# A change to a kernel

A Trainium2 kernel in Tile for eight cores. Each change is traced through the code before it is run; then its result is given, and at the end why.

## The inputs

From the reference program:

~~~python
kernel_name = 'mk_prb_d1_jaxref_r4_9e46e3'
_drawn_inputs = setup_float32
def setup_float32(seed: int=0):
    np.random.seed(seed)
    _w = jnp.asarray
    def _L0_attn_setup():
        import jax, jax.numpy as jnp
        import numpy as np
        B, T, D, H = (2, 512, 256, 16)
        key = jax.random.key(0)
        k0, k1, k2, k3 = jax.random.split(key, 4)
        s = 0.02
        return {'x': jax.random.normal(k0, (B, T, D), dtype=jnp.float32), 'Wqkv': jax.random.normal(k1, (3 * D, D), dtype=jnp.float32) * s, 'Wout': jax.random.normal(k2, (D, D), dtype=jnp.float32) * s, 'bout': jax.random.normal(k3, (D,), dtype=jnp.float32) * s}
    _L0_attn_in = _L0_attn_setup()
    def _L0_ffn_setup():
        import jax, jax.numpy as jnp
        import numpy as np
        BLOCK = 16
        _GRID = jnp.array([0.0, 0.5, 1.0, 1.5, 2.0, 3.0, 4.0, 6.0], dtype=jnp.float32)
        _MID = jnp.array([0.25, 0.75, 1.25, 1.75, 2.5, 3.5, 5.0], dtype=jnp.float32)
        def fp4_quant_dequant(x):
            shape = x.shape
            xb = x.reshape(shape[:-1] + (shape[-1] // BLOCK, BLOCK))
            scale = jnp.max(jnp.abs(xb), axis=-1, keepdims=True) / 6.0
            scale = jnp.maximum(scale, jnp.float32(1e-12))
            xn = xb / scale
            idx = jnp.searchsorted(_MID, jnp.abs(xn))
            q = _GRID[idx] * jnp.sign(xn) * scale
            return q.reshape(shape)
        def fp4_linear(x, w):
            xq = fp4_quant_dequant(x)
            wq = fp4_quant_dequant(w)
            return jnp.einsum('bsk,nk->bsn', xq, wq)
        key = jax.random.key(0)
        k1, k2, k3, k4 = jax.random.split(key, 4)
        H, I = (256, 704)
        x = jax.random.normal(k1, (4, 1024, H), dtype=jnp.float32)
        w_gate = jax.random.normal(k2, (I, H), dtype=jnp.float32) * 0.02
        w_up = jax.random.normal(k3, (I, H), dtype=jnp.float32) * 0.02
        w_down = jax.random.normal(k4, (H, I), dtype=jnp.float32) * 0.02
        return {'x': x, 'w_gate': w_gate, 'w_up': w_up, 'w_down': w_down}
    _L0_ffn_in = _L0_ffn_setup()
    _d = {'L0_attn_x': _L0_attn_in['x'], 'L0_attn_Wqkv': _L0_attn_in['Wqkv'], 'L0_attn_Wout': _L0_attn_in['Wout'], 'L0_attn_bout': _L0_attn_in['bout'], 'L0_ffn_w_gate': _L0_ffn_in['w_gate'], 'L0_ffn_w_up': _L0_ffn_in['w_up'], 'L0_ffn_w_down': _L0_ffn_in['w_down']}
    _x0 = _d['L0_attn_x']
    _d['L0_attn_x'] = jax.random.normal(jax.random.fold_in(jax.random.key(0), 1), (4, 2048, 256), dtype=_x0.dtype)
    del _x0
    return _d
def setup_float32(seed=0):
    import zlib
    import numpy as np
    out = dict(_drawn_inputs(seed))
    spreads = {}
    factors = {'L0_attn_Wqkv': 8.0,
     'L0_attn_Wout': 8.0,
     'L0_attn_bout': 62.08,
     'L0_ffn_w_gate': 8.0,
     'L0_ffn_w_up': 8.0,
     'L0_ffn_w_down': 8.0}
    for name, (base, spread) in spreads.items():
        noise = np.random.default_rng([zlib.crc32(name.encode()), seed]).standard_normal(out[name].shape)
        drawn = base * np.exp(spread * noise) if base else spread * noise
        out[name] = jnp.asarray(drawn.astype(out[name].dtype))
    for name, factor in factors.items():
        out[name] = (out[name] * factor).astype(out[name].dtype)
    return out
def setup_inputs():
    return {k: jnp.asarray(v).astype(jnp.bfloat16) for k, v in setup_float32(0).items()}
~~~

## The kernel

This version passes the check below. Parts that the changes do not touch are left out, as marked.

~~~python
import concourse.bass as bass
import concourse.tile as tile
from concourse import mybir
F32 = mybir.dt.float32
BF16 = mybir.dt.bfloat16
F16 = mybir.dt.float16
I32 = mybir.dt.int32
ACT = mybir.ActivationFunctionType
ALU = mybir.AluOpType
AX = mybir.AxisListType
ENG = mybir.EngineType
BIG = -1.0e30
ONES = 65536.0
EPS = 2.0**-84
FLOOR = 2.0**-100
TWO22 = 2.0**22
SIXTH = (1.0 / 6.0) * (1.0 + 2.0**-20)
def input_shard_spec():
    eight = ("core_a", "core_b", "hbm")
    return {
        "L0_attn_x": (("core_a", "core_b"), None, None),
        "L0_ffn_w_gate": (eight, None),
        "L0_ffn_w_up": (eight, None),
        "L0_ffn_w_down": (eight, None),
    }
def _pieces(qlo, qhi, in_order):
    pcs = []
    for m in range(qhi // 64):
        qs = max(qlo, 64 * m)
        pcs.append((m, qs, qhi - qs, 64 * m >= qlo))
    units, rest = [], list(pcs)
    while rest:
        u = [rest.pop(0)]
        left = 512 - u[0][2]
        while True:
            fit = [p for p in rest if p[2] <= left]
            if not fit:
                break
            p = max(fit, key=lambda z: z[2])
            rest.remove(p)
            u.append(p)
            left -= p[2]
        units.append(u)
    if in_order:
        units.sort(key=lambda u: max(p[0] for p in u))
    return units
def kernel(tc, ins, outs):
    nc = tc.nc
    with (
        tc.sbuf_pool(name="const", bufs=1) as const,
        tc.sbuf_pool(name="work", bufs=2) as work,
        tc.sbuf_pool(name="ppool", bufs=6) as ppool,
        tc.tile_pool(name="dram", bufs=2, space=bass.MemoryType.DRAM) as dram,
        tc.tile_pool(name="ps_s", bufs=3, space=bass.MemoryType.PSUM) as ps_s,
        tc.tile_pool(name="ps_o", bufs=1, space=bass.MemoryType.PSUM) as ps_o,
        tc.tile_pool(name="ps_m", bufs=1, space=bass.MemoryType.PSUM) as ps_m,
    ):
        with tc.manual_schedule(engines={ENG.PE, ENG.Activation, ENG.DVE, ENG.Pool}):
            _body(tc, nc, ins, outs, const, work, ppool, dram, ps_s, ps_o, ps_m)
def _body(tc, nc, ins, outs, const, work, ppool, dram, ps_s, ps_o, ps_m):
    x = ins["L0_attn_x"]
    wqkv, wout, bout = ins["L0_attn_Wqkv"], ins["L0_attn_Wout"], ins["L0_attn_bout"]
    wg, wu, wd = ins["L0_ffn_w_gate"], ins["L0_ffn_w_up"], ins["L0_ffn_w_down"]
    out = outs[0]
    rsp = nc.sync.partition_id() % 2
    xv = x[0].rearrange("(t p w) d -> w p t d", p=128, w=2)
    xo = const.tile([128, 8, 256], BF16, name="xo")
    xt = work.tile([128, 8, 256], BF16, name="xt", tag="xt", bufs=1)
    own, oth = xv[bass.ds(rsp, 1)], xv[bass.ds(1 - rsp, 1)]
    wqn = work.tile([128, 6, 256], BF16, name="wqn", tag="h", bufs=4)
    won = const.tile([128, 2, 256], BF16, name="won")
    gun = const.tile([88, 2, 256], BF16, name="gun")
    wdn = work.tile([32, 704], BF16, name="wdn", tag="h", bufs=4)
    woT = [const.tile([128, 256], BF16, name=f"woT{c}") for c in range(4)]
# ... lines 75 to 84 left out
    io = const.tile([128, 128], I32, name="io")
    nc.gpsimd.iota(io[:], pattern=[[1, 128]], base=0, channel_multiplier=-1)
    iop = const.tile([128, 1], I32, name="iop")
    nc.gpsimd.iota(iop[:], pattern=[[0, 1]], base=0, channel_multiplier=1)
    iod = const.tile([128, 2, 64], I32, name="iod")
    nc.gpsimd.iota(iod[:], pattern=[[-32, 2], [1, 64]], base=0, channel_multiplier=0)
    zero = const.tile([128, 1], F32, name="zero")
    nc.vector.memset(zero[:], 0.0)
    warm = const.tile([128, 1], F32, name="warm")
    nc.scalar.activation(warm[:], zero[:], ACT.Exp)
    wqT = const.tile([128, 2, 16, 32], BF16, name="wqT")
    wkT = const.tile([128, 2, 16, 32], BF16, name="wkT")
    wvT = const.tile([128, 2, 256], BF16, name="wvT")
    nc.vector.memset(wqT[:], 0.0)
    nc.vector.memset(wkT[:], 0.0)
    neghalf = const.tile([128, 16], F32, name="neghalf")
    nc.vector.memset(neghalf[:], -0.5)
    iof = const.tile([128, 128], F32, name="iof")
    nc.vector.tensor_copy(iof[:], io[:])
    idb = const.tile([128, 128], BF16, name="idb")
    idh = const.tile([128, 128], F16, name="idh")
    nc.vector.tensor_scalar(out=idb[:], in0=iof[:], scalar1=0.0, scalar2=None, op0=ALU.is_equal)
    sel = const.tile([128, 32], BF16, name="sel")
    with nc.allow_low_precision("one-hot sums"):
        nc.vector.tensor_reduce(
            out=sel[:], in_=idb[:].rearrange("p (g j) -> p j g", g=4), axis=AX.X, op=ALU.add
        )
    rowm = const.tile([128, 1], F32, name="rowm")
    nc.vector.tensor_copy(rowm[:], sel[:, 16:17])
    CLS = ((0, 2, 0.0), (2, 8, 20.0), (8, 32, 35.0), (32, 512, 50.0))
    shiftpat = const.tile([128, 512], BF16, name="shiftpat")
    for a, b, c in CLS:
        nc.vector.tensor_scalar(
            out=shiftpat[:, a:b], in0=rowm[:].to_broadcast([128, b - a]), scalar1=-4.0 * c, scalar2=None, op0=ALU.mult
        )
    shift50 = const.tile([128, 1], F32, name="shift50")
    nc.vector.tensor_copy(shift50[:], shiftpat[:, 511:512])
    vA = const.tile([128, 16, 16, 32], BF16, name="vA")
    def masks():
        nc.vector.tensor_scalar(out=iop[:], in0=iop[:], scalar1=31, scalar2=None, op0=ALU.bitwise_and)
        pmod = const.tile([128, 1], F32, name="pmod")
        nc.vector.tensor_copy(pmod[:], iop[:])
        dif = const.tile([128, 2, 64], F32, name="dif")
        nc.vector.tensor_copy(dif[:], iod[:])
        nc.vector.tensor_scalar(out=dif[:], in0=dif[:], scalar1=pmod[:], scalar2=None, op0=ALU.subtract)
        mboth = const.tile([128, 2, 2, 64], BF16, name="mboth")
        for par in range(2):
            nc.vector.tensor_scalar(
                out=mboth[:, par], in0=dif[:], scalar1=float(par), scalar2=BIG, op0=ALU.is_ge, op1=ALU.mult
            )
        nc.vector.tensor_copy(maskk[:, :, 0, :], mboth[:, 1])
        rdv = nc.vector.partition_id() % 2
        nc.vector.tensor_copy(maskk[:, :, 1, :].unsqueeze(1), mboth[:, bass.ds(rdv, 1)])
        nc.vector.tensor_copy(idh[:], idb[:])
    maskk = const.tile([128, 2, 2, 64], BF16, name="maskk")
    mv = const.tile([128, 16, 2], F32, name="mv")
    rstd = const.tile([128, 16], F32, name="rstd")
    ve = const.tile([128, 16], F32, name="ve")
    def src(s):
        return xo[:, s] if s < 8 else xt[:, s - 8]
    nmean = const.tile([128, 16], F32, name="nmean")
    def ln_stats(slots):
        prev = None
        for s in list(slots) + [None]:
            if s is not None:
                st = work.tile([128, 6], F32, name="st", bufs=4)
                nc.vector.bn_stats(out=st[:], in_=src(s))
            if prev:
                nc.vector.bn_aggr(out=mv[:, prev[0]], in_=prev[1][:])
            prev = (s, st)
    def ln_rstd(a, b, step=1):
        sl = slice(a, b, step)
        nc.vector.tensor_scalar(out=ve[:, sl], in0=mv[:, sl, 1], scalar1=1e-5, scalar2=None, op0=ALU.add)
        nc.gpsimd.tensor_tensor(out=rstd[:, sl], in0=ve[:, sl], in1=neghalf[:, sl], op=ALU.pow)
    xnT = work.tile([128, 2, 16, 2, 64], BF16, name="xnT", tag="xnT", bufs=1)
    def ln_apply(s):
        xn = work.tile([128, 256], BF16, name="xn", bufs=4)
        nc.vector.tensor_scalar(
            out=xn[:], in0=src(s), scalar1=mv[:, s, 0:1], scalar2=rstd[:, s : s + 1], op0=ALU.subtract, op1=ALU.mult
        )
        return xn
    def half(dt=F32, shape=None):
        return ps_m.tile(shape or [128, 512], dt, name="m", tag="m")
    def big():
        return ps_s.tile([128, 2, 512], F32, name="s", tag="s")
    def evac(eng, dst, srcap):
        if eng is nc.scalar:
            nc.scalar.activation(dst, srcap, ACT.Identity)
        else:
            nc.vector.tensor_copy(dst, srcap)
    def ln_transpose(banks, slots, xns, eng):
        for i, (s, xn) in enumerate(zip(slots, xns)):
            pt = banks[i // 2].bitcast(BF16).rearrange("p (a k d) -> p a k d", a=4, k=2)[:, i % 2]
            for k in range(2):
                nc.tensor.transpose(pt[:, k], xn[:, k * 128 : (k + 1) * 128], idb[:])
        for i, s in enumerate(slots):
            pt = banks[i // 2].bitcast(BF16).rearrange("p (a k d) -> p a k d", a=4, k=2)[:, i % 2]
            t, par = s % 8, s // 8
            evac(eng, xnT[:, :, 2 * t : 2 * t + 2, par, :], pt.rearrange("p k (m i) -> p k m i", m=2))
# ... lines 184 to 196 left out
    qT = [const.tile([128, 1024], BF16, name=f"qT{c}") for c in range(4)]
    kT = [const.tile([128, 2048], BF16, name=f"kT{c}") for c in range(4)]
    def q_mm(pq, c, g):
        for k in range(2):
            nc.tensor.matmul(
                pq, lhsT=wqT[:, k, 4 * c : 4 * c + 4, :], rhs=xnT[:, k, 8 * g : 8 * g + 8, 0, :],
                start=(k == 0), stop=(k == 1),
            )
    def q_evac(pq, c, g):
        a = 512 * g
        if g:
            nc.vector.tensor_scalar(
                out=qT[c][:, a : a + 512], in0=pq, scalar1=shift50[:], scalar2=None, op0=ALU.add
            )
        else:
            nc.vector.tensor_tensor(out=qT[c][:, 0:512], in0=pq, in1=shiftpat[:], op=ALU.add)
    def k_mm(pk, c, m0, nb):
        for k in range(2):
            nc.tensor.matmul(
                pk, lhsT=wkT[:, k, 4 * c : 4 * c + 4, :], rhs=xnT[:, k, m0 : m0 + nb],
                start=(k == 0), stop=(k == 1),
            )
    def k_evac(pk, c, m0, nb):
        nc.vector.tensor_scalar(
            out=kT[c][:, m0 * 128 : (m0 + nb) * 128], in0=pk, scalar1=rowm[:], scalar2=None, op0=ALU.add
        )
    def k_proj(c, m0, nb):
        pk = half()
        k_mm(pk[:, : nb * 128], c, m0, nb)
        k_evac(pk[:, : nb * 128], c, m0, nb)
    def q_proj(c, g):
        pq = half()
        q_mm(pq[:], c, g)
        q_evac(pq[:], c, g)
    def v_proj(m, n=2, pv=None):
        pv = half()[:] if pv is None else pv
        pv = pv.rearrange("p (m d) -> p m d", m=2)
        for j in range(n):
            for k in range(2):
                nc.tensor.matmul(pv[:, j], lhsT=xnT[:, k, m + j], rhs=wvT[:, k], start=(k == 0), stop=(k == 1))
        nc.vector.tensor_copy(vA[:, m : m + n, :, 0:16], pv[:, :n].rearrange("p m (h d) -> p m h d", h=16))
    oT = [const.tile([128, 1024], BF16, name=f"oT{c}") for c in range(4)]
    def score_offs(unit):
        offs, off = [], 0
        for p in unit:
            offs.append(off)
            off += p[2]
        return offs, off
    def scores(c, unit, offs, ss, heads):
        for (m, q0, w, masked), off in zip(unit, offs):
            for g in heads:
                r = slice(32 * g, 32 * g + 32)
                nc.tensor.matmul(
                    ss[g // 2][:, g % 2, off : off + w], lhsT=kT[c][r, m * 128 : (m + 1) * 128],
                    rhs=qT[c][r, q0 : q0 + w], start=True, stop=not masked, tile_position=(32 * g, 0),
                )
            if masked:
                for hf in range(2):
                    for g in heads:
                        r = slice(32 * g, 32 * g + 32)
                        nc.tensor.matmul(
                            ss[g // 2][:, g % 2, off + 32 * hf : off + 32 * hf + 32], lhsT=maskk[r, hf],
                            rhs=sel[r, :], start=False, stop=(hf == 1), tile_position=(32 * g, 0),
                        )
    def exps(s, tot):
        p = ppool.tile([128, 2, 512], BF16, name="p", tag="p")
        nc.scalar.activation(p[:, :, :tot], s[:, :, :tot], ACT.Exp, scale=0.25)
        return p
    def av(o, c, unit, ps, offs, g0, last):
        for (m, q0, w, masked), off in zip(unit, offs):
            for g in range(4):
                nc.tensor.matmul(
                    o[32 * g : 32 * g + 32, q0 - g0 : q0 - g0 + w], lhsT=vA[:, m, 4 * c + g, :],
                    rhs=ps[g // 2][:, g % 2, off : off + w], start=(m == 0), stop=last and m == unit[-1][0], tile_position=(0, 32 * g),
                )
    two = {}
    def norm_dma(o, c, g0, w, sums):
        n = w // 32
        if w == 512:
            ob = work.tile([128, 512], F32, name="ob", bufs=2)
            rb = work.tile([128, 512], F32, name="rb", bufs=2)
        else:
            if not two:
                two["ob"] = work.tile([128, 4, 256], F32, name="ob2", tag="xt", bufs=1)
                two["rb"] = work.tile([128, 4, 256], F32, name="rb2", tag="xnT", bufs=1)
# ... lines 282 to 284 left out
        lc = work.tile([128, 16], F32, name="lc", bufs=5)
        for g in range(4):
            nc.sync.dma_start(out=lc[32 * g : 32 * g + 32, :n], in_=ob[32 * g + 16 : 32 * g + 17, :w])
        rd = dram.tile([4, 512], F32, name="rd", bufs=5)
        yield t + 4.0, "v"
        rc = work.tile([128, 16], F32, name="rc", bufs=5)
# ... lines 291 to 300 left out
    acc = const.tile([128, 16], F32, name="acc")
    def divide(dst, num, rec, sums):
        if sums is None:
            nc.vector.tensor_tensor(out=dst, in0=num, in1=rec, op=ALU.mult)
        else:
            nc.vector.scalar_tensor_tensor(
                out=dst, in0=num, scalar=EPS, in1=rec, op0=ALU.add, op1=ALU.mult, accum_out=sums
            )
    def norm_now(o, c, g0, w, sums=None):
        oc = work.tile([128, 128], F32, name="oc", bufs=2)
        nc.vector.tensor_copy(oc[:, :w], o[:, :w])
        rh = work.tile([128, 128], F32, name="rh", bufs=2)
        nc.vector.stream_shuffle(rh[:, :w], oc[:, :w], [16] * 32)
        nc.vector.tensor_scalar(out=rh[:, :w], in0=rh[:, :w], scalar1=FLOOR, scalar2=None, op0=ALU.max)
        nc.vector.reciprocal(rh[:, :w], rh[:, :w])
        divide(oT[c][:, g0 : g0 + w], oc[:, :w], rh[:, :w], sums)
    wsh = const.tile([128, 544], BF16, name="wsh")
    wall = const.tile([128, 8, 544], BF16, name="wall")
    resid = const.tile([128, 8, 256], F32, name="resid")
    xqT = const.tile([128, 2, 1024], F16, name="xqT")
    def quantise(dst, srcap, nblk, np_=128):
        n = nblk * 16
        while flight[0] >= 2:
            yield ck.now + 0.5, "v"
        flight[0] += 1
        am = work.tile([128, 64], F32, name="am", bufs=3)
        sb = srcap.rearrange("p (n e) -> p n e", e=16)
        nc.vector.tensor_reduce(out=am[:np_, :nblk], in_=sb, axis=AX.X, op=ALU.max, apply_absolute_value=True)
        sc = work.tile([128, 2, 64], F32, name="sc", bufs=4)
        nc.vector.tensor_scalar(
            out=sc[:np_, 1, :nblk], in0=am[:np_, :nblk], scalar1=SIXTH, scalar2=1e-12, op0=ALU.mult, op1=ALU.max
        )
        nc.vector.reciprocal(sc[:np_, 0, :nblk], sc[:np_, 1, :nblk])
        bc = [sc[:np_, i, :nblk].unsqueeze(2).to_broadcast([np_, nblk, 16]) for i in range(2)]
        v = work.tile([128, 704], F32, name="qv", bufs=3)
        c = work.tile([128, 704], F32, name="qc", bufs=2)
        vv, cc = v[:np_, :n], c[:np_, :n]
        vb = vv.rearrange("p (n e) -> p n e", e=16)
        td = ck.dv(0.3 + n * 0.00105 + nblk * 0.0061)
        nc.gpsimd.tensor_tensor(out=vb, in0=sb, in1=bc[0], op=ALU.mult)
        yield ck.po(n * 0.0021, td) + 0.1, "v"
        nc.vector.tensor_scalar(
            out=cc.bitcast(I32), in0=vv.bitcast(I32), scalar1=0x7FF00000, scalar2=None, op0=ALU.bitwise_and
        )
        nc.vector.tensor_scalar(out=cc, in0=cc, scalar1=1.5, scalar2=TWO22, op0=ALU.max, op1=ALU.mult)
        td = ck.dv(0.13 + n * 0.00105)
        nc.gpsimd.tensor_tensor(out=vv, in0=vv, in1=cc, op=ALU.add)
        nc.gpsimd.tensor_tensor(out=vv, in0=vv, in1=cc, op=ALU.subtract)
        nc.gpsimd.tensor_tensor(out=dst.rearrange("p (n e) -> p n e", e=16), in0=vb, in1=bc[1], op=ALU.mult)
        flight[0] -= 1
        yield ck.po(n * 0.0063, td) + 0.1, "m"
    def w_chain():
# ... lines 353 to 355 left out
        gq = work.tile([88, 2, 256], F16, name="gq", tag="h", bufs=4)
        yield from quantise(gq[:].rearrange("p n k -> p (n k)"), gun[:].rearrange("p n k -> p (n k)"), 32, 88)
        pt = half(F16, [128, 4, 88])
        for k in range(2):
            for j in range(2):
                nc.tensor.transpose(pt[:, 2 * k + j], gq[:, j, k * 128 : (k + 1) * 128], idh[:88, :88])
        nc.vector.tensor_copy(wsh[:, 0:352].bitcast(F16), pt[:].rearrange("p n k -> p (n k)"))
        ck.dv(0.3)
        yield 0, "v"
        dq = const.tile([32, 704], BF16, name="dq")
        yield from quantise(dq[:], wdn[:], 44, 32)
        pt = half(BF16, [128, 6, 32])
        for j in range(6):
            kk = min(128, 704 - 128 * j)
            nc.tensor.transpose(pt[:kk, j], dq[:, 128 * j : 128 * j + kk], idb[:32, :32])
        nc.vector.tensor_copy(wsh[:, 352:512], pt[:, 0:5].rearrange("p j n -> p (j n)"))
        nc.vector.tensor_copy(wsh[0:64, 512:544], pt[0:64, 5])
        t = ck.dv(0.4)
        cc.remote_dma_broadcast_einops(wall[:], wsh[:], remote_sem=cc.sems[0], repeat="R p f -> S p R f")
        cc.wait_inc(cc.sems[0], 16, acquire=[wall[:]])
        yield t + 6.0, "v"
    def w_o_chain():
        yield 0, "v"
        wop = work.tile([128, 2, 16, 32], BF16, name="wop", tag="h", bufs=4)
        nc.gpsimd.memset(wop[:], 0.0)
        nc.gpsimd.tensor_scalar(
            out=wop[:, 0, :, 0:16], in0=won[:, 0].rearrange("p (h d) -> p h d", h=16), scalar1=ONES, scalar2=None,
            op0=ALU.mult,
        )
        nc.gpsimd.tensor_scalar(
            out=wop[:, 1, :, 0:16], in0=won[:, 1].rearrange("p (h d) -> p h d", h=16), scalar1=ONES, scalar2=None,
            op0=ALU.mult,
        )
        yield ck.po(2.0, ck.now), "m"
        for c in (0, 2):
            pt = half(BF16, [128, 2, 2, 128])
            for i in range(2):
                for u in range(2):
                    nc.tensor.transpose(
                        pt[:, i, u], wop[:, u, 4 * (c + i) : 4 * (c + i) + 4, :].rearrange("p h d -> p (h d)"), idb[:]
                    )
            for i in range(2):
                nc.vector.tensor_copy(woT[c + i][:], pt[:, i].rearrange("p u k -> p (u k)"))
            ck.dv(0.4)
            yield 0, "m"
        nc.sync.dma_start(out=woT[0][16:17, :], in_=bout[:].unsqueeze(0))
    def x_chain(t):
        yield 0, "v"
        xq = work.tile([128, 2, 256], F16, name="xq", bufs=2)
        xf = work.tile([128, 2, 256], F32, name="xf", bufs=2)
        for j in range(2):
            nc.vector.tensor_scalar(
                out=xf[:, j], in0=xo[:, t + j], scalar1=mv[:, t + j, 0:1], scalar2=rstd[:, t + j : t + j + 1],
                op0=ALU.subtract, op1=ALU.mult,
            )
        ck.dv(0.5)
        yield from quantise(xq[:].rearrange("p t d -> p (t d)"), xf[:].rearrange("p t d -> p (t d)"), 32)
        pt = half(F16, [128, 2, 2, 128])
        for j in range(2):
            for k in range(2):
                nc.tensor.transpose(pt[:, k, j], xq[:, j, k * 128 : (k + 1) * 128], idh[:])
        nc.vector.tensor_copy(xqT[:, :, t * 128 : (t + 2) * 128], pt[:].rearrange("p k j i -> p k (j i)"))
        ck.dv(0.4)
        xdone.update((t, t + 1))
    gview = [[wall[:, :, 176 * k + 88 * w : 176 * k + 88 * w + 88].bitcast(F16) for w in range(2)] for k in range(2)]
    def ffn_chain(t):
        h = work.tile([128, 704], F32, name="h", tag="h", bufs=4)
        for i in range(2):
            yield 0, "big"
            gu = big()
            def mm(w):
                for k in range(2):
                    nc.tensor.matmul(
                        gu[:, w, :352].rearrange("p (r n) -> p r n", r=4), lhsT=xqT[:, k, t * 128 : (t + 1) * 128],
                        rhs=gview[k][w][:, 4 * i : 4 * i + 4], start=(k == 0), stop=(k == 1),
                    )
                ck.pe(0.6)
            mm(0)
            th = work.tile([128, 352], F32, name="th", bufs=2)
            late.append(lambda gu=gu, th=th: nc.scalar.activation(th[:], gu[:, 0, :352], ACT.Tanh, scale=0.5))
            yield ck.now + 0.8, "v"
            mm(1)
            a = h[:, 352 * i : 352 * i + 352]
            nc.vector.scalar_tensor_tensor(
                out=a, in0=th[:], scalar=1.0, in1=gu[:, 0, :352], op0=ALU.add, op1=ALU.mult
            )
            nc.vector.scalar_tensor_tensor(
                out=a, in0=a, scalar=0.5, in1=gu[:, 1, :352], op0=ALU.mult, op1=ALU.mult
            )
            ck.dv(1.0)
        yield 0, "v"
        hq = work.tile([128, 704], BF16, name="hq", bufs=2)
        yield from quantise(hq[:], h[:], 44)
        hT = work.tile([128, 6, 128], BF16, name="hT", bufs=2)
        pt = half(BF16, [128, 6, 128])
        for j in range(6):
            kk = min(128, 704 - 128 * j)
            nc.tensor.transpose(pt[:kk, j], hq[:, 128 * j : 128 * j + kk], idb[:])
        nc.vector.tensor_copy(hT[:, 0:5], pt[:, 0:5])
        nc.vector.tensor_copy(hT[0:64, 5], pt[0:64, 5])
        td = ck.dv(0.6)
        ck.pe(0.65)
        yield td + 0.1, "m"
        py = half(F32, [128, 256])
        for j in range(6):
            kk = min(128, 704 - 128 * j)
            nc.tensor.matmul(
                py[:], lhsT=hT[:kk, j], rhs=wall[:kk, :, 352 + 32 * j : 384 + 32 * j], start=(j == 0), stop=(j == 5)
            )
        nc.vector.tensor_tensor(out=resid[:, t], in0=py[:], in1=xo[:, t], op=ALU.add)
        ck.dv(0.35)
        ck.pe(1.3)
        fdone.add(t)
    mine = const.tile([128, 8, 256], BF16, name="mine")
    SENDS = ((4, 8), (2, 4), (1, 2), (0, 1))
    every = [const.tile([128, 8, b - a, 256], BF16, name=f"every{i}") for i, (a, b) in enumerate(SENDS[:3])]
    mlast = const.tile([128, 258], BF16, name="mlast")
    elast = const.tile([128, 8, 258], BF16, name="elast")
    bad = const.tile([128, 4], F32, name="bad")
    ov = out.rearrange("b (t p w) d -> w p b t d", p=128, w=2)
    def out_proj(t):
        py = half(F32, [128, 256])
        for c in range(4):
            nc.tensor.matmul(
                py[:], lhsT=oT[c][:, t * 128 : (t + 1) * 128], rhs=woT[c][:], start=(c == 0), stop=(c == 3)
            )
        nc.vector.tensor_tensor(out=mine[:, t] if t else mlast[:, 0:256], in0=py[:], in1=resid[:, t], op=ALU.add)
        ck.dv(0.35)
        ck.pe(0.85)
    def flag(i):
        n = 128 * (SENDS[i][1] - SENDS[i][0])
        ok = work.tile([128, 4], F32, name="ok", bufs=2)
        nc.vector.tensor_scalar(
            out=ok[:], in0=acc[:, 4 * i : 4 * i + 4], scalar1=n * (1.0 + 2.0**-16), scalar2=None, op0=ALU.is_le
        )
        low = work.tile([128, 1], F32, name="low", bufs=2)
        nc.vector.tensor_reduce(out=low[:], in_=ok[:], axis=AX.X, op=ALU.min)
        nc.vector.tensor_scalar(
            out=bad[:, i : i + 1], in0=low[:], scalar1=0.5, scalar2=rowm[:], op0=ALU.is_lt, op1=ALU.mult
        )
    def send(cc, i, sem):
        a, b = SENDS[i]
        if i == 3:
            cc.remote_dma_broadcast_einops(elast[:], mlast[:], remote_sem=sem, repeat="R p f -> S p R f")
# ... lines 500 to 511 left out
    def slow_path():
        notrow = work.tile([128, 1], F32, name="notrow")
# ... lines 514 to 517 left out
        fm = work.tile([128, 2, 2, 64], F32, name="fm", tag="qv", bufs=3)
        nc.vector.tensor_scalar(out=fm[:, :, 0], in0=df, scalar1=0.0, scalar2=BIG, op0=ALU.is_gt, op1=ALU.mult)
        fo = work.tile([128, 2, 2, 64], F32, name="fo", tag="qv", bufs=3)
# ... lines 521 to 526 left out
        neg = work.tile([128, 16, 32], BF16, name="neg", tag="qc", bufs=2)
        nc.vector.memset(neg[:], 0.0)
        for t in range(8):
            mx = work.tile([128, 16, 4], F32, name="mx", tag="am", bufs=3)
            nch = (t + 2) // 2
            for c in range(4):
                for pr in range(2):
                    for j in range(nch):
                        w = min(512, 256 * (t + 1) - 512 * j)
                        sp = big()
                        for i in range(2):
                            g = 2 * pr + i
                            r = slice(32 * g, 32 * g + 32)
                            nc.tensor.matmul(
                                sp[:, i, :w], lhsT=qT[c][r, 128 * t : 128 * t + 128],
                                rhs=kT[c][r, 512 * j : 512 * j + w], start=True, stop=True, tile_position=(32 * g, 0),
                            )
                        if j == nch - 1:
                            for i in range(2):
                                nc.vector.tensor_tensor(
                                    out=sp[:, i, w - 256 : w], in0=sp[:, i, w - 256 : w],
                                    in1=fm[:].rearrange("p b r j -> p (b r j)"), op=ALU.add,
                                )
                        h = 4 * c + 2 * pr
                        nc.vector.tensor_reduce(out=mx[:, h : h + 2, j], in_=sp[:, :, :w], axis=AX.X, op=ALU.max)
            m1 = work.tile([128, 16], F32, name="m1")
            nc.vector.tensor_reduce(out=m1[:], in_=mx[:, :, :nch], axis=AX.X, op=ALU.max)
            nc.vector.tensor_scalar(out=neg[:, :, 16], in0=m1[:], scalar1=-1.0, scalar2=None, op0=ALU.mult)
            for c in range(4):
                pt = half(BF16, [128, 128])
                nc.tensor.transpose(pt[:], neg[:, 4 * c : 4 * c + 4, :].rearrange("p g j -> p (g j)"), idb[:])
                q = qT[c][:, 128 * t : 128 * t + 128]
                nc.vector.tensor_tensor(out=q, in0=q, in1=pt[:], op=ALU.add)
        for ta, tb in SENDS:
            for c in range(4):
                o = ps_o.tile([128, 512], F32, name="o", tag="o")
                units = _pieces(128 * ta, 128 * tb, False)
                for ui, unit in enumerate(units):
                    offs, tot = score_offs(unit)
                    ss = [big(), big()]
                    scores(c, unit, offs, ss, (0, 1, 2, 3))
                    ps = [exps(p, tot) for p in ss]
                    av(o, c, unit, ps, offs, 128 * ta, ui == len(units) - 1)
                for a in range(ta, tb):
                    norm_now(o[:, 128 * (a - ta) : 128 * (a - ta) + 128], c, 128 * a, 128)
        for t in range(8):
            out_proj(t)
        with tc.collective(
            replica_groups=[list(range(8))], shared_outs=[elast[:]] + [e[:] for e in every], sems=len(SENDS)
        ) as c2:
            for i in range(len(SENDS)):
                send(c2, i, c2.sems[i])
    class Clock:
        now = dve = pool = 0.0
        credit = 1.0
        used = 0.0
        def pe(self, cost):
            self.credit -= cost
            self.used += cost
        def dv(self, cost):
            self.dve = max(self.dve, self.now) + cost
            return self.dve
        def po(self, cost, after):
            self.pool = max(self.pool, after + 0.15) + cost
            return self.pool
    ck = Clock()
    TRACE = False
    xdone, fdone, late, flight = set(), set(), [], [0]
    class Bg:
        def __init__(self):
            self.procs, self.mused = [], 0
        def add(self, name, gen, front=False):
            e = [name, gen, 0, "v"]
            self.procs.insert(0 if front else len(self.procs), e)
            self.step(e)
        def step(self, e):
            try:
                e[2], e[3] = next(e[1])
            except StopIteration:
                self.procs.remove(e)
        def run(self, ms, slack, bigs=0):
            did = False
            ms = ms - self.mused if ms else 0
            while ck.dve <= ck.now + slack:
                for e in self.procs:
                    if e[2] <= ck.now + 0.3 and (ck.credit > 0 or e[3] == "v") and (e[3] == "v" or e[3] == "m" and ms or e[3] == "big" and bigs):
                        break
                else:
                    break
                if e[3] == "m":
                    ms -= 1
                    self.mused += 1
                if e[3] == "big":
                    bigs -= 1
                    did = True
                self.step(e)
            return did
        def need(self, *names):
            for e in list(self.procs):
                while e in self.procs and e[0] in names:
                    self.step(e)
    bg = Bg()
    cc_cm = tc.collective(
        replica_groups=[list(range(8))], shared_outs=[wall[:], elast[:]] + [e[:] for e in every], sems=1 + len(SENDS)
    )
    cc = cc_cm.__enter__()
    def warm_pe(n):
        wb = half()
        for _ in range(n):
            nc.tensor.matmul(
                wb[:], lhsT=wqT[:, 0, 0:4, :], rhs=wkT[:, 0].rearrange("p a b -> p (a b)"), start=True, stop=True
            )
    warm_pe(6)
    for which in (0, 1):
        w_attn(which, nc.scalar)
    warm_pe(6)
    ln_stats((4, 5, 6, 7))
    ln_rstd(4, 8)
    ln_stats((0, 8))
    ln_rstd(0, 9, 8)
    ln_stats((1, 9))
    hb = [big(), big()]
    for i, s in enumerate((4, 5, 6, 7)):
        ln_transpose([hb[i // 2][:, i % 2]], (s,), [ln_apply(s)], nc.scalar)
    hb = half()
    ln_transpose([hb[:]], (0, 8), [ln_apply(0), ln_apply(8)], nc.vector)
    nc.gpsimd.memset(vA[:, 0:2, :, 16:32], ONES)
    ln_stats((2, 10))
    ln_rstd(1, 3)
    ln_rstd(9, 11)
    nc.gpsimd.memset(vA[:, 2:16, :, 16:32], ONES)
    hb = big()
    k_mm(hb[:, 1, :256], 0, 0, 2)
    q_mm(hb[:, 0], 0, 1)
    k_evac(hb[:, 1, :256], 0, 0, 2)
    q_evac(hb[:, 0], 0, 1)
    kv_head = []
    PAIRS = {1: (1, 9, 2, 10), 3: (3, 11, 12), 5: (13, 14), 7: (15,)}
    xns = {}
    def kv_stats(t):
        ln_stats(PAIRS[t])
        if t == 3:
            ln_rstd(3, 4)
            ln_rstd(11, 13)
        else:
            ln_rstd(PAIRS[t][0], PAIRS[t][-1] + 1)
        ck.dv(0.45 * len(PAIRS[t]))
    def kv_apply(t):
        xns[t] = [ln_apply(s) for s in PAIRS[t]]
        ck.dv(0.27 * len(PAIRS[t]))
    def kv_t(t):
        hb = big()
        ln_transpose([hb[:, 0], hb[:, 1]], PAIRS[t], xns[t], nc.vector)
        ck.dv(0.2 * len(PAIRS[t]))
        ck.pe(0.2 * len(PAIRS[t]))
    def kv_k(t):
        n = min(2, 8 - t)
        k_proj(0, 2 * t, 2 * n)
        ck.dv(0.35 * n)
        ck.pe(0.45 * n)
    def kv_v(t):
        n = min(2, 8 - t)
        pb = big()
        for i in range(2 * n):
            for k in range(2):
                nc.tensor.matmul(
                    pb[:, i // 2, 256 * (i % 2) : 256 * (i % 2) + 256], lhsT=xnT[:, k, 2 * t + i], rhs=wvT[:, k],
                    start=(k == 0), stop=(k == 1),
                )
        nc.vector.tensor_copy(
            vA[:, 2 * t : 2 * t + 2 * n, :, 0:16], pb[:, :n].rearrange("p b (m h d) -> p (b m) h d", m=2, h=16)
        )
        ck.dv(0.6 * n)
        ck.pe(0.9 * n)
    def v_first():
        w_attn(2, nc.vector)
        v_proj(0)
        ck.dv(1.2)
    kv_apply(1)
    BEFORE = {
        0: [(kv_t, 1)], 1: [(kv_k, 1)], 2: [(kv_v, 1)], 3: [(kv_t, 3)], 4: [(kv_k, 3)], 5: [(kv_v, 3)],
        6: [(kv_t, 5)], 7: [(kv_k, 5)], 8: [(kv_v, 5)], 9: [(kv_t, 7)], 10: [(kv_k, 7)], 11: [(kv_v, 7)],
    }
    AFTER = {0: [(kv_stats, 3)], 2: [(kv_apply, 3)], 4: [(kv_stats, 5)], 5: [(kv_apply, 5)], 7: [(kv_stats, 7)], 8: [(kv_apply, 7)]}
    def kq(c):
        for m0 in range(0, 16, 4):
            yield 0, "m"
            k_proj(c, m0, 4)
            ck.dv(0.7)
            ck.pe(0.9)
        for g in (1, 0):
            yield 0, "m"
            q_proj(c, g)
            ck.dv(0.7)
            ck.pe(0.9)
    def q00():
        yield 0, "m"
        q_proj(0, 0)
        ck.dv(0.7)
        ck.pe(0.9)
    def x_all(tiles):
        for t in tiles:
            yield from x_chain(t)
    def ffn_all(tiles):
        for t in tiles:
            while t not in xdone or any(e[0] == "w" for e in bg.procs):
                yield ck.now + 1, "v"
            yield from ffn_chain(t)
    bg.add("w", w_chain())
    bg.add("x", x_all((4, 6, 0, 2)))
    for i, t in enumerate((4, 5, 6, 7)):
        bg.add(f"f{i}", ffn_all((t, t - 4)))
    bg.add("wo", w_o_chain())
    bg.add("q0", q00())
    for c in (1, 2, 3):
        bg.add(f"kq{c}", kq(c))
    work_list = []
    for gi, (ta, tb) in enumerate(SENDS):
        for c in range(4):
            units = _pieces(128 * ta, 128 * tb, gi == 0 and c == 0)
            for ui, unit in enumerate(units):
                work_list.append((gi, c, ui, unit, ui == len(units) - 1))
    def finish(i):
        yield 0, "v"
        a, b = SENDS[i]
        while any(e[0] == "n" for e in bg.procs) or not all(t in fdone for t in range(a, b)):
            yield ck.now + 0.5, "v"
        for t in range(a, b):
            yield 0, "m"
            out_proj(t)
        flag(i)
        send(cc, i, cc.sems[1 + i])
    def after_av(gi, c, o, last):
        if not last:
            return
        a, b = SENDS[gi]
        sums = acc[:, 4 * gi + c : 4 * gi + c + 1]
        if gi < 2:
            bg.add("n", norm_dma(o, c, 128 * a, 128 * (b - a), sums), True)
        else:
            norm_now(o, c, 128 * a, 128 * (b - a), sums)
            ck.dv(1.3)
        if c == 3 and gi < 3:
            bg.add("fin", finish(gi), True)
    prev = None
    o = None
    borrowed = False
    for gi, c, ui, unit, last in work_list:
        if ui == 0:
            if gi == 0 and c:
                bg.need(f"kq{c}")
            if gi == 1 and c == 0:
                bg.need("q0")
        if gi == 0 and c == 0 and ui:
            pass
        offs, tot = score_offs(unit)
        bg.mused = 0
        ss = [big(), big()]
        for _ in range(int((1000 - ck.used / 0.00083) / 450) if gi < 2 else 0):
            nc.tensor.matmul(ss[0][:, 0], lhsT=idb[:], rhs=qT[0][:, 512:1024], start=True, stop=True)
        ck.used = 0.0
        if borrowed:
            scores(c, unit, offs, ss, (0, 1))
            if prev:
                av(*prev[0])
                after_av(*prev[1])
                prev = None
            scores(c, unit, offs, ss, (2, 3))
        else:
            scores(c, unit, offs, ss, (0, 1, 2, 3))
        first = gi == 0 and c == 0
        if first and ui in BEFORE:
            borrowed = False
            for f, t in BEFORE[ui]:
                f(t)
                borrowed = f is not kv_k
            if ui == 0:
                v_first()
        else:
            borrowed = bg.run(0, 2.5, 1)
        pa = exps(ss[0], tot)
        for f in late:
            f()
            ck.now += 0.35
        late.clear()
        pb = exps(ss[1], tot)
        ck.now += tot * 4 * 0.000833 + 0.1
        ck.credit = min(2.0, ck.credit + 1.8)
        if TRACE:
            print(f"{ck.now:7.1f} dve {ck.dve - ck.now:5.1f} pool {ck.pool - ck.now:5.1f} credit {ck.credit:5.1f}", gi, c, ui, [(e[0], round(e[2] - ck.now, 1), e[3]) for e in bg.procs], sorted(fdone))
        if first:
            for f, t in AFTER.get(ui, ()):
                f(t)
            if ui == 5:
                masks()
                ck.dv(1.0)
            if ui >= 6:
                bg.run(0, 0.5)
            if 6 <= ui <= 11:
                bg.step(next(e for e in bg.procs if e[0] == "kq1"))
                bg.mused = 1
        else:
            e = next((e for e in bg.procs if e[0] == f"kq{c + 1}"), None)
            if gi == 0 and ui in (1, 3, 5, 7, 9, 10) and e:
                bg.step(e)
                bg.mused = 1
            bg.run(1, 2.0)
        if prev:
            av(*prev[0])
            after_av(*prev[1])
        if ui == 0:
            o = ps_o.tile([128, 512], F32, name="o", tag="o")
        prev = ((o, c, unit, (pa, pb), offs, 128 * SENDS[gi][0], last), (gi, c, o, last))
        if not first or ui >= 5:
            bg.run(1, 1.0 if first else 2.0)
    av(*prev[0])
    after_av(*prev[1])
    for _ in range(500):
        if not bg.procs:
            break
        ck.now += 1.0
        ck.credit = 100.0
        for f in late:
            f()
        late.clear()
        bg.run(9, 100, 9)
    flag(3)
    nc.vector.memset(mlast[:, 257:258], 0.0)
# ... lines 855 to 858 left out
    anyf = const.tile([128, 1], BF16, name="anyf")
    nc.vector.tensor_reduce(out=anyf[:], in_=elast[:, :, 256], axis=AX.X, op=ALU.max)
    pf = half(F32, [1, 1])
    nc.tensor.matmul(pf[:], lhsT=anyf[:], rhs=anyf[:], start=True, stop=True)
    flagi = const.tile([1, 1], I32, name="flagi")
    nc.vector.tensor_copy(flagi[:], pf[:])
# ... lines 865 to 868 left out
~~~

## The check

Each version is built for the chip and then run in the instruction-level simulator with its race detector on. The run must end, and the outputs must be finite and agree with the reference within bounds. A version can fail by a data race, a semaphore race, a deadlock, NaN or inf, wrong values, a read of memory that it has not written, or a refusal by the build. The simulator fills memory that was never written with NaN and refuses most reads of bytes that still belong to an earlier tile. Tile gives a tile its slot at its first write; tiles of one tag take their slots in the order in which the code first writes them, while other ready work may be reordered; a deadlock over slots is found when the kernel is built.

## Change 1, to the kernel above

~~~diff
--- before.py
+++ after.py
@@ -51,9 +51,9 @@
         tc.sbuf_pool(name="work", bufs=2) as work,
         tc.sbuf_pool(name="ppool", bufs=6) as ppool,
         tc.tile_pool(name="dram", bufs=2, space=bass.MemoryType.DRAM) as dram,
-        tc.tile_pool(name="ps_s", bufs=3, space=bass.MemoryType.PSUM) as ps_s,
+        tc.tile_pool(name="ps_s", bufs=2, space=bass.MemoryType.PSUM) as ps_s,
         tc.tile_pool(name="ps_o", bufs=1, space=bass.MemoryType.PSUM) as ps_o,
-        tc.tile_pool(name="ps_m", bufs=1, space=bass.MemoryType.PSUM) as ps_m,
+        tc.tile_pool(name="ps_m", bufs=3, space=bass.MemoryType.PSUM) as ps_m,
     ):
         with tc.manual_schedule(engines={ENG.PE, ENG.Activation, ENG.DVE, ENG.Pool}):
             _body(tc, nc, ins, outs, const, work, ppool, dram, ps_s, ps_o, ps_m)
@@ -420,29 +420,25 @@
     gview = [[wall[:, :, 176 * k + 88 * w : 176 * k + 88 * w + 88].bitcast(F16) for w in range(2)] for k in range(2)]
     def ffn_chain(t):
         h = work.tile([128, 704], F32, name="h", tag="h", bufs=4)
-        for i in range(2):
-            yield 0, "big"
-            gu = big()
-            def mm(w):
+        for i in range(4):
+            yield 0, "g"
+            held[0] += 1
+            gu = half(F32, [128, 2, 176])
+            for w in range(2):
                 for k in range(2):
                     nc.tensor.matmul(
-                        gu[:, w, :352].rearrange("p (r n) -> p r n", r=4), lhsT=xqT[:, k, t * 128 : (t + 1) * 128],
-                        rhs=gview[k][w][:, 4 * i : 4 * i + 4], start=(k == 0), stop=(k == 1),
+                        gu[:, w].rearrange("p (r n) -> p r n", r=2), lhsT=xqT[:, k, t * 128 : (t + 1) * 128],
+                        rhs=gview[k][w][:, 2 * i : 2 * i + 2], start=(k == 0), stop=(k == 1),
                     )
-                ck.pe(0.6)
-            mm(0)
-            th = work.tile([128, 352], F32, name="th", bufs=2)
-            late.append(lambda gu=gu, th=th: nc.scalar.activation(th[:], gu[:, 0, :352], ACT.Tanh, scale=0.5))
-            yield ck.now + 0.8, "v"
-            mm(1)
-            a = h[:, 352 * i : 352 * i + 352]
-            nc.vector.scalar_tensor_tensor(
-                out=a, in0=th[:], scalar=1.0, in1=gu[:, 0, :352], op0=ALU.add, op1=ALU.mult
-            )
-            nc.vector.scalar_tensor_tensor(
-                out=a, in0=a, scalar=0.5, in1=gu[:, 1, :352], op0=ALU.mult, op1=ALU.mult
-            )
-            ck.dv(1.0)
+            ck.pe(0.4)
+            th = work.tile([128, 176], F32, name="th", bufs=3)
+            late.append(lambda gu=gu, th=th: nc.scalar.activation(th[:], gu[:, 0], ACT.Tanh, scale=0.5))
+            yield ck.now + 1.0, "v"
+            a = h[:, 176 * i : 176 * i + 176]
+            nc.vector.scalar_tensor_tensor(out=a, in0=th[:], scalar=1.0, in1=gu[:, 0], op0=ALU.add, op1=ALU.mult)
+            nc.vector.scalar_tensor_tensor(out=a, in0=a, scalar=0.5, in1=gu[:, 1], op0=ALU.mult, op1=ALU.mult)
+            held[0] -= 1
+            ck.dv(0.6)
         yield 0, "v"
         hq = work.tile([128, 704], BF16, name="hq", bufs=2)
         yield from quantise(hq[:], h[:], 44)
@@ -590,11 +586,11 @@
             self.pool = max(self.pool, after + 0.15) + cost
             return self.pool
     ck = Clock()
-    TRACE = False
-    xdone, fdone, late, flight = set(), set(), [], [0]
+    POST = 2
+    xdone, fdone, late, flight, held = set(), set(), [], [0], [0]
     class Bg:
         def __init__(self):
-            self.procs, self.mused = [], 0
+            self.procs = []
         def add(self, name, gen, front=False):
             e = [name, gen, 0, "v"]
             self.procs.insert(0 if front else len(self.procs), e)
@@ -606,19 +602,14 @@
                 self.procs.remove(e)
         def run(self, ms, slack, bigs=0):
             did = False
-            ms = ms - self.mused if ms else 0
             while ck.dve <= ck.now + slack:
                 for e in self.procs:
-                    if e[2] <= ck.now + 0.3 and (ck.credit > 0 or e[3] == "v") and (e[3] == "v" or e[3] == "m" and ms or e[3] == "big" and bigs):
+                    if e[2] <= ck.now + 0.3 and (ck.credit > 0 or e[3] == "v") and (e[3] == "v" or e[3] == "m" and ms or e[3] == "g" and ms and held[0] < 2):
                         break
                 else:
                     break
-                if e[3] == "m":
+                if e[3] in "mg":
                     ms -= 1
-                    self.mused += 1
-                if e[3] == "big":
-                    bigs -= 1
-                    did = True
                 self.step(e)
             return did
         def need(self, *names):
@@ -645,9 +636,8 @@
     ln_stats((0, 8))
     ln_rstd(0, 9, 8)
     ln_stats((1, 9))
-    hb = [big(), big()]
-    for i, s in enumerate((4, 5, 6, 7)):
-        ln_transpose([hb[i // 2][:, i % 2]], (s,), [ln_apply(s)], nc.scalar)
+    for s in (4, 5, 6, 7):
+        ln_transpose([half()[:]], (s,), [ln_apply(s)], nc.scalar)
     hb = half()
     ln_transpose([hb[:]], (0, 8), [ln_apply(0), ln_apply(8)], nc.vector)
     nc.gpsimd.memset(vA[:, 0:2, :, 16:32], ONES)
@@ -655,11 +645,11 @@
     ln_rstd(1, 3)
     ln_rstd(9, 11)
     nc.gpsimd.memset(vA[:, 2:16, :, 16:32], ONES)
-    hb = big()
-    k_mm(hb[:, 1, :256], 0, 0, 2)
-    q_mm(hb[:, 0], 0, 1)
-    k_evac(hb[:, 1, :256], 0, 0, 2)
-    q_evac(hb[:, 0], 0, 1)
+    hk, hq = half(), half()
+    k_mm(hk[:, :256], 0, 0, 2)
+    q_mm(hq[:], 0, 1)
+    k_evac(hk[:, :256], 0, 0, 2)
+    q_evac(hq[:], 0, 1)
     kv_head = []
     PAIRS = {1: (1, 9, 2, 10), 3: (3, 11, 12), 5: (13, 14), 7: (15,)}
     xns = {}
@@ -675,8 +665,7 @@
         xns[t] = [ln_apply(s) for s in PAIRS[t]]
         ck.dv(0.27 * len(PAIRS[t]))
     def kv_t(t):
-        hb = big()
-        ln_transpose([hb[:, 0], hb[:, 1]], PAIRS[t], xns[t], nc.vector)
+        ln_transpose([half()[:] for _ in PAIRS[t][::2]], PAIRS[t], xns[t], nc.vector)
         ck.dv(0.2 * len(PAIRS[t]))
         ck.pe(0.2 * len(PAIRS[t]))
     def kv_k(t):
@@ -686,16 +675,8 @@
         ck.pe(0.45 * n)
     def kv_v(t):
         n = min(2, 8 - t)
-        pb = big()
-        for i in range(2 * n):
-            for k in range(2):
-                nc.tensor.matmul(
-                    pb[:, i // 2, 256 * (i % 2) : 256 * (i % 2) + 256], lhsT=xnT[:, k, 2 * t + i], rhs=wvT[:, k],
-                    start=(k == 0), stop=(k == 1),
-                )
-        nc.vector.tensor_copy(
-            vA[:, 2 * t : 2 * t + 2 * n, :, 0:16], pb[:, :n].rearrange("p b (m h d) -> p (b m) h d", m=2, h=16)
-        )
+        for i in range(n):
+            v_proj(2 * t + 2 * i)
         ck.dv(0.6 * n)
         ck.pe(0.9 * n)
     def v_first():
@@ -780,65 +761,47 @@
         if gi == 0 and c == 0 and ui:
             pass
         offs, tot = score_offs(unit)
-        bg.mused = 0
-        ss = [big(), big()]
-        for _ in range(int((1000 - ck.used / 0.00083) / 450) if gi < 2 else 0):
-            nc.tensor.matmul(ss[0][:, 0], lhsT=idb[:], rhs=qT[0][:, 512:1024], start=True, stop=True)
-        ck.used = 0.0
-        if borrowed:
-            scores(c, unit, offs, ss, (0, 1))
-            if prev:
-                av(*prev[0])
-                after_av(*prev[1])
-                prev = None
-            scores(c, unit, offs, ss, (2, 3))
-        else:
-            scores(c, unit, offs, ss, (0, 1, 2, 3))
         first = gi == 0 and c == 0
+        kqe = next((e for e in bg.procs if e[0] == f"kq{c + 1}"), None)
+        sa = big()
+        scores(c, unit, offs, [sa, sa], (0, 1))
+        pa = exps(sa, tot)
+        for f in late:
+            f()
+            ck.now += 0.22
+        late.clear()
         if first and ui in BEFORE:
-            borrowed = False
             for f, t in BEFORE[ui]:
                 f(t)
-                borrowed = f is not kv_k
             if ui == 0:
                 v_first()
+        elif gi == 0 and kqe and ui in (1, 3, 5, 7, 9, 10):
+            bg.step(kqe)
         else:
-            borrowed = bg.run(0, 2.5, 1)
-        pa = exps(ss[0], tot)
-        for f in late:
-            f()
-            ck.now += 0.35
-        late.clear()
-        pb = exps(ss[1], tot)
+            bg.run(1, 2.0)
+        sb = big()
+        scores(c, unit, offs, [sb, sb], (2, 3))
+        pb = exps(sb, tot)
         ck.now += tot * 4 * 0.000833 + 0.1
         ck.credit = min(2.0, ck.credit + 1.8)
-        if TRACE:
-            print(f"{ck.now:7.1f} dve {ck.dve - ck.now:5.1f} pool {ck.pool - ck.now:5.1f} credit {ck.credit:5.1f}", gi, c, ui, [(e[0], round(e[2] - ck.now, 1), e[3]) for e in bg.procs], sorted(fdone))
+        if prev:
+            av(*prev[0])
+            after_av(*prev[1])
+        if ui == 0:
+            o = ps_o.tile([128, 512], F32, name="o", tag="o")
+        prev = ((o, c, unit, (pa, pb), offs, 128 * SENDS[gi][0], last), (gi, c, o, last))
         if first:
             for f, t in AFTER.get(ui, ()):
                 f(t)
             if ui == 5:
                 masks()
                 ck.dv(1.0)
-            if ui >= 6:
-                bg.run(0, 0.5)
             if 6 <= ui <= 11:
                 bg.step(next(e for e in bg.procs if e[0] == "kq1"))
-                bg.mused = 1
+            elif ui > 4:
+                bg.run(1, 1.0)
         else:
-            e = next((e for e in bg.procs if e[0] == f"kq{c + 1}"), None)
-            if gi == 0 and ui in (1, 3, 5, 7, 9, 10) and e:
-                bg.step(e)
-                bg.mused = 1
-            bg.run(1, 2.0)
-        if prev:
-            av(*prev[0])
-            after_av(*prev[1])
-        if ui == 0:
-            o = ps_o.tile([128, 512], F32, name="o", tag="o")
-        prev = ((o, c, unit, (pa, pb), offs, 128 * SENDS[gi][0], last), (gi, c, o, last))
-        if not first or ui >= 5:
-            bg.run(1, 1.0 if first else 2.0)
+            bg.run(POST, 2.0)
     av(*prev[0])
     after_av(*prev[1])
     for _ in range(500):
~~~

### Trace

1. Diff in order, without judgement.
 - Pools: `ps_s` goes from 3 to 2 slots, `ps_m` from 1 to 3.
 - `ffn_chain`: four trips instead of two. `gu` moves from `big()` to `half(F32, [128, 2, 176])`, the yield mode becomes "g", `held` counts open `gu` tiles, `th` is [128,176] with 3 slots, and the DVE part comes after `yield ck.now + 1.0, "v"`.
 - `Bg.run`: "g" needs `ms` and `held[0] < 2`; `mused` goes away.
 - Preamble, `kv_t`, `kv_v`: `big()` tiles become `half()` tiles.
 - Main loop: one score tile at a time (`sa`, `sb`), and `late` is flushed after `pa`. A background slot sits between `pa` and `sb`, and `bg.run(POST, 2.0)` ends the unit. Warm-up matmuls are removed.

2. PSUM space. A `big()` tile is 2*512*4 = 4096 bytes, two banks. The new total is 2*2 + 1 + 3 = 8 banks; the old one was 3*2 + 1 + 1 = 8. The Trainium skill's PSUM page gives 8 banks, so it fits exactly.

3. `gu` shape and accumulation. 2*176*4 = 1408 bytes lies in one bank. The w=0 group (k=0,1) is finished before w=1 opens with `start=True`. The PSUM page says that clears written-bits over the bank but not data, so w=0 keeps its sums. `gview[k][w][:, 2*i : 2*i+2]` covers ranks 0..1 at i=0, 4..5 at i=2 and 6..7 at i=3. Columns `176*i` run to 528..703, filling 704. Each `scalar_tensor_tensor` has one PSUM input and one SBUF input, which is legal.

4. Score tiles. `scores(..., [sa, sa], (0, 1))` uses `ss[0]`, and `[sb, sb]` with heads (2, 3) uses `ss[1]`, each with `g % 2` planes 0 and 1. Next unit's `sa` needs the previous `pa` exp, already issued on ACT; `sb` likewise. In `slow_path`, `ss = [big(), big()]` needs two slots, and exps follow at once. No cycle appears here.

5. Could the "m" slots deadlock? By the count in `held`, at most two `gu` tiles are open, which would leave one slot for projections and transposes that are evacuated on the spot. `kv_t(1)` and `kv_t(3)` take two halves each and the preamble's `hk, hq` two, but only while `held` is 0: for `first`, units 0..11 use `BEFORE`, and background runs occur only at ui 5, so no FFN has started. Slots come from a free pool. Closed.

6. `next(e for e in bg.procs if e[0] == "kq1")` at ui 6..11 makes six steps; `kq` has 4 + 2 = 6 projections. At ui 5, `bg.run(1, 1.0)` can take one "m", but `q0` precedes `kq1` in the list, so `kq1` keeps its six. Closed.

7. `o` order: previous `av` and `after_av`, then `ps_o.tile`, as before. `xn` lists and `xns` are unchanged; `v_proj(2*t + 2*i)` covers the same m values as the old `kv_v`: for t=1, 2..5; for t=7, 14..15.

8. Now the order of `th`. Its writer is the lambda `nc.scalar.activation(th[:], gu[:, 0], ...)`, emitted only when `for f in late: f()` runs. Its reader is `in0=th[:]` in the chain's next step. Is every flush between the two? The old code took the "big" step in `bg.run(0, 2.5, 1)`, directly before the flush in the same unit; later runs there had `bigs=0`. So the flush always came first.

9. New code, "g" taken in the end run. Say two are taken at time T, with resumption T+1.0. In the next unit `pa` is issued, then the flush emits both tanh and moves the clock to T+0.44. The mid run needs T+1.0 <= T+0.74, which fails. The unit then adds 512*4*0.000833 + 0.1 = 1.8, and the end run resumes them, after their tanh. This case is right.

10. New code, "g" taken in the mid run. The flush has just run and `late` is empty; `bg.run(1, 2.0)` has `ms=1`, so the branch `e[3] == "g" and ms and held[0] < 2` admits it at time T. The lambda joins `late` and resumption is T+1.0. No flush follows in this unit. `ck.now` becomes T+1.8 (tot 512) or T+1.6 (tot 448), then `bg.run(POST, 2.0)` tests T+1.0 <= T+2.1. The chain is eligible as "v", without credit or `ms`. If `ck.dve <= ck.now + 2.0`, it emits the DVE ops reading `th` before any instruction writes `th`; the tanh comes only after the next unit's `pa`.

11. Is a mid-run "g" reached? It requires a chain in state "g" with `held` below 2. The branch is reached in every unit of gi=0, c=3 and of gi >= 1, and earlier in the units that neither use `BEFORE` nor step `kqe`. Per c there are 13 units for gi=0 alone, and 8 tiles * 4 = 32 "g" steps must be placed. Two simple ways arise:
 - `x_chain` ends an "m" step in an end run and f0 takes the remaining `ms`. Then `held` is 1, and f1, made ready by the same `xdone.update((t, t + 1))`, waits in "g" for the mid run.
 - `w` ends in a mid run, the due f0 poll turns to "g" in the same loop, and `ms=1` is spent on it.
 "fin" `out_proj` steps, at the front of the list, also consume both `ms` of an end run.

12. Could the DVE backlog always hide it? The run bound of 2.0 is the same in both places, and a mid run that admits "g" has `ck.dve <= T + 2`. "g" itself adds nothing to `dve`. After 1.8 of clock the backlog is about 0.2 plus what `after_av` (1.3 at most, gi >= 2) adds, so the end run normally proceeds. A front "v" process may delay it, but not across all 32 trips.

13. Does anything else close it? Dependencies follow the traced accesses: with no earlier write of this `th`, the read has nothing to wait for. The later tanh would be ordered after the read instead. The slot is given at first write, so the read names bytes this tile has never filled. The tail loop does not repeat the fault: there `ck.now += 1.0` and the flush precede each run.

14. Among the left-out lines, those of `norm_dma` and `w_chain` can shift timing of the background list; exact units cannot be fixed from the page. Space, shapes and slot cycles close. The remaining fault is step 10: `th` read before its tanh is emitted, likely at several of 32 trips. The forecast is a read of unwritten memory; a build stop over the unallocated tile is the next possibility.

Verdict before the run: it reads memory that it has not written, or goes out of bounds (chance of passing: 17 in 100).

### Result

The version read memory that it had not written, or went out of bounds.

~~~text
concourse.bass_interp.WorkerFailure: Worker process crashed during simulation: 1 (exit code 1), 2 (exit code 1), 3 (exit code 1), 4 (exit code 1), 5 (exit code 1), 6 (exit code 1), 7 (exit code 1), 8 (exit code 1)
Worker 1 raised RuntimeError: Attempt to read data for sbuf tensor th_1608 (id: 238) accessed memory that's potentially conflicting with
- th_1523 (line 434, id: 232)
~~~

## Trying a fix

Step 10 found it. The DVE read of `th_1608` (id 238) precedes its tanh, so its bytes still belong to `th_1523` (id 232, line 434). The repair must hold the reader until the queued lambda is flushed; waiting in the chain covers every run, and `late` has no other producer.

~~~diff
--- before.py
+++ after.py
@@ -433,6 +433,9 @@
             ck.pe(0.4)
             th = work.tile([128, 176], F32, name="th", bufs=3)
-            late.append(lambda gu=gu, th=th: nc.scalar.activation(th[:], gu[:, 0], ACT.Tanh, scale=0.5))
+            job = lambda gu=gu, th=th: nc.scalar.activation(th[:], gu[:, 0], ACT.Tanh, scale=0.5)
+            late.append(job)
             yield ck.now + 1.0, "v"
+            while job in late:
+                yield ck.now + 0.5, "v"
             a = h[:, 176 * i : 176 * i + 176]
             nc.vector.scalar_tensor_tensor(out=a, in0=th[:], scalar=1.0, in1=gu[:, 0], op0=ALU.add, op1=ALU.mult)
~~~

A chain now resumes only after its own lambda has left `late`, so every read of `th` follows its tanh in the code. The poll of 0.5 exceeds the 0.3 margin, so `run` cannot spin. `held` stays up longer, but still at most 2 of 3 `ps_m` slots are held and `th` has 3. The remaining risk is a slot deadlock over `hT` or `hq`, with 2 slots for four chains, in the shifted order. Chance of passing: 80 in 100.

The patched version passed the check.

The pass confirms that holding the reader until its tanh has been emitted is enough in the simulator; the patched version was not run on a chip. It shows no `hT` or `hq` deadlock in this order. The patch cures the fault. A held chain keeps its `gu` slot longer. Moving the flush to just after the mid-unit slot is another place, untested. That `late` has no other producer holds for the printed lines only.

## Why change 1 failed

The rule comes from the check as stated: most reads of bytes that still belong to an earlier tile are refused, this one among them. A tile gets its slot at its first write, and Tile can order a read only after a write that the code has already emitted. Before the change, the one run inside the main loop that admitted "big" stood directly before the flush, and in the tail loop the next flush preceded the next run, so the tanh was emitted before its chain could resume. A chip would be harmed (not run): with no earlier write to depend on, VectorE would multiply stale SBUF bytes into `h`.

The trace in hindsight. Step 10 decided it, and step 13 holds: the read names bytes that this tile has never filled.

One false figure, in step 12: backlog "about 0.2 plus what `after_av`" adds. Later "v" steps of the same mid run add to it too; a 704-column `quantise` start adds 0.3 + 0.739 + 0.268, about 1.31, so about 1.5 can remain before `after_av`. That is under 2.0 alone, but not with the 1.3 charged after `norm_now`, so in such a unit the end run can be held back until after the next flush. The 0.2 also holds for tot 512 only: in gi=3, with tot 192, the clock gains about 0.74, so up to 1.26 remains, and the 1.3 of `norm_now` alone brings it to about 2.56. The words "1.3 at most" are also not shown, because the cost of `norm_dma` is in left-out lines.

Step 10 gives only tot 512 and 448. The units of `_pieces` also have tot 256, 192 and 128. With 128, the last unit of each c in gi=1, the clock gains about 0.53, so T+1.0 <= T+0.83 fails and the next flush comes first. The early read is therefore not possible in every unit.

Step 11's two routes were guesses about schedule. The result shows that some early read occurred, not by which route. The slot and PSUM doubts of steps 2 to 5 are settled for the simulator by the patched version, which keeps those lines.

To carry over. When a generator queues a producing instruction for a later flush and a clock estimate decides its resumption, check every place that can resume it for a flush in between. Moving a scheduling call to the other side of the flush can remove that order.
